# A change to a kernel

A Trainium2 kernel in Tile for eight cores. Each change is traced through the code before it is run; then its result is given, and at the end why.

## The inputs

From the reference program:

~~~python
kernel_name = 'mk_sandwich_d1_jaxref_r8_e04fa8'
_drawn_inputs = setup_float32
def setup_float32(seed: int=0):
    np.random.seed(seed)
    _w = jnp.asarray
    def _L0_attn_setup():
        import jax, jax.numpy as jnp
        import numpy as np
        DIM = 256
        HIDDEN = 256
        HEADS = 4
        HD = HIDDEN // HEADS
        EPS = 1e-06
        BATCH = 4
        SEQ = 256
        key = jax.random.key(0)
        k0, k1, k2, k3 = jax.random.split(key, 4)
        s = 0.02
        x = jax.random.normal(k0, (BATCH, SEQ, DIM), dtype=jnp.float32)
        W_in = jax.random.normal(k1, (HIDDEN, DIM), dtype=jnp.float32) * s
        W_gate = jax.random.normal(k2, (4 * HIDDEN, HIDDEN), dtype=jnp.float32) * s
        b_gate = jnp.zeros((4 * HIDDEN,), dtype=jnp.float32)
        rms_w = jnp.ones((HD,), dtype=jnp.float32)
        W_out = jax.random.normal(k3, (DIM, HIDDEN), dtype=jnp.float32) * s
        return {'x': x, 'W_in': W_in, 'W_gate': W_gate, 'b_gate': b_gate, 'rms_w': rms_w, 'W_out': W_out}
    _L0_attn_in = _L0_attn_setup()
    def _L0_ffn_setup():
        import jax, jax.numpy as jnp
        import numpy as np
        ALPHA = 1.702
        LIMIT = 7.0
        TOP_K = 4
        B, S, H = (1, 128, 256)
        E, D = (16, 256)
        key = jax.random.key(0)
        ks = jax.random.split(key, 7)
        s = 0.02
        return {'hidden_states': jax.random.normal(ks[0], (B, S, H), dtype=jnp.float32), 'router_weight': jax.random.normal(ks[1], (E, H), dtype=jnp.float32) * s, 'router_bias': jax.random.normal(ks[2], (E,), dtype=jnp.float32) * s, 'gate_up_proj': jax.random.normal(ks[3], (E, H, 2 * D), dtype=jnp.float32) * s, 'gate_up_proj_bias': jax.random.normal(ks[4], (E, 2 * D), dtype=jnp.float32) * s, 'down_proj': jax.random.normal(ks[5], (E, D, H), dtype=jnp.float32) * s, 'down_proj_bias': jax.random.normal(ks[6], (E, H), dtype=jnp.float32) * s}
    _L0_ffn_in = _L0_ffn_setup()
    _d = {'L0_attn_x': _L0_attn_in['x'], 'L0_attn_W_in': _L0_attn_in['W_in'], 'L0_attn_W_gate': _L0_attn_in['W_gate'], 'L0_attn_b_gate': _L0_attn_in['b_gate'], 'L0_attn_rms_w': _L0_attn_in['rms_w'], 'L0_attn_W_out': _L0_attn_in['W_out'], 'L0_ffn_router_weight': _L0_ffn_in['router_weight'], 'L0_ffn_router_bias': _L0_ffn_in['router_bias'], 'L0_ffn_gate_up_proj': _L0_ffn_in['gate_up_proj'], 'L0_ffn_gate_up_proj_bias': _L0_ffn_in['gate_up_proj_bias'], 'L0_ffn_down_proj': _L0_ffn_in['down_proj'], 'L0_ffn_down_proj_bias': _L0_ffn_in['down_proj_bias']}
    _x0 = _d['L0_attn_x']
    _d['L0_attn_x'] = jax.random.normal(jax.random.fold_in(jax.random.key(0), 1), (16, 256, 256), dtype=_x0.dtype)
    del _x0
    return _d
def setup_float32(seed=0):
    import zlib
    import numpy as np
    out = dict(_drawn_inputs(seed))
    spreads = {'L0_attn_b_gate': (0.0, 0.1), 'L0_attn_rms_w': (1.0, 0.2)}
    factors = {}
    for name, (base, spread) in spreads.items():
        noise = np.random.default_rng([zlib.crc32(name.encode()), seed]).standard_normal(out[name].shape)
        drawn = base * np.exp(spread * noise) if base else spread * noise
        out[name] = jnp.asarray(drawn.astype(out[name].dtype))
    for name, factor in factors.items():
        out[name] = (out[name] * factor).astype(out[name].dtype)
    return out
def setup_inputs():
    return {k: jnp.asarray(v).astype(jnp.bfloat16) for k, v in setup_float32(0).items()}
~~~

## The kernel

This version passes the check below. Lines that stand in the diff are not repeated here, as marked.

~~~python
from concourse import mybir, bass
from concourse.masks import make_identity
import math
dt = mybir.dt
# ... lines 5 to 13 stand in the diff
    nc = tc.nc
    V, S, G, T, D = nc.vector, nc.scalar, nc.gpsimd, nc.tensor, nc.sync
    c7 = 11.914 / (1.0 + math.exp(-11.914))
    with (
# ... lines 18 to 28 stand in the diff
        def gbank(dtype=F32, n=512):
            return pg.tile([128, n], dtype, name="gu", tag="gu")
        x_src = ins["L0_attn_x"][:].rearrange("b (p n) d -> b p n d", p=128)
# ... lines 32 to 54 stand in the diff
        V.memset(ho32[64:128, 1:2], 1.0 / 64)
        hones = cp.tile([128, 2], F32R, name="hones")
        V.tensor_copy(hones[:], ho32[:])
        on32 = cp.tile([1, 128], F32, name="on32")
# ... lines 59 to 141 stand in the diff
            gv = gub[:].rearrange("e (kd p two) -> e two kd p", kd=2, two=2)
            for gu in range(2):
# ... lines 144 to 355 stand in the diff
~~~

## The check

Each version is built for the chip and then run in the instruction-level simulator with its race detector on. The run must end, and the outputs must be finite and agree with the reference within bounds. A version can fail by a data race, a semaphore race, a deadlock, NaN or inf, wrong values, a read of memory that it has not written, or a refusal by the build. The simulator fills memory that was never written with NaN and refuses most reads of bytes that still belong to an earlier tile. Tile gives a tile its slot at its first write; tiles of one tag take their slots in the order in which the code first writes them, while other ready work may be reordered; a deadlock over slots is found when the kernel is built.

## Change 1, to the kernel above

~~~diff
--- before.py
+++ after.py
@@ -5,9 +5,11 @@
 AF = mybir.ActivationFunctionType
 OP = mybir.AluOpType
 AX = mybir.AxisListType.X
+ET = mybir.EngineType
 BF, F32, F32R = dt.bfloat16, dt.float32, dt.float32r
 E = 16
-LAG = 3
+LAG = 5
+SLAG = 2
 def input_shard_spec():
     return {"L0_attn_x": (("core_a", "core_b", "hbm"), None, None)}
 def kernel(tc, ins, outs):
@@ -18,11 +20,12 @@
         tc.sbuf_pool(name="const", bufs=1) as cp,
         tc.sbuf_pool(name="wts", bufs=1) as wp,
         tc.sbuf_pool(name="act", bufs=1) as ap,
-        tc.sbuf_pool(name="moe", bufs=6) as mp,
+        tc.sbuf_pool(name="moe", bufs=8) as mp,
         tc.tile_pool(name="dram", bufs=1, space=bass.MemoryType.DRAM) as dp,
         tc.psum_pool(name="pa", bufs=3) as pa,
         tc.psum_pool(name="pg", bufs=4) as pg,
         tc.psum_pool(name="po", bufs=1) as po,
+        tc.manual_schedule(engines={ET.PE, ET.Activation, ET.DVE, ET.Pool, ET.SP}),
     ):
         def abank(dtype=F32, n=512):
             return pa.tile([128, n], dtype, name="at", tag="at")
@@ -32,23 +35,50 @@
         x_sb = [cp.tile([128, 2, 256], BF, name=f"x_sb{b}") for b in range(2)]
         D.dma_start(x_sb[0][:], x_src[0])
         win = cp.tile([128, 2, 256], BF, name="win")
-        D.dma_start(win[:], ins["L0_attn_W_in"][:].rearrange("(k p) d -> p k d", p=128))
-        wg = cp.tile([128, 4, 2, 256], BF, name="wg")
-        wg_src = ins["L0_attn_W_gate"][:].rearrange("(hp two t j) h -> hp two j t h", hp=2, two=2, t=4)
+        S.dma_start(win[:], ins["L0_attn_W_in"][:].rearrange("(k p) d -> p k d", p=128))
+        wg = [cp.tile([128, 4, 256], BF, name=f"wg{i}") for i in range(2)]
+        wg_src = ins["L0_attn_W_gate"][:].rearrange("(i r p) h -> i p r h", i=2, p=128)
+        for i in range(2):
+            D.dma_start(wg[i][:], wg_src[i])
+        wz = cp.tile([128, 512], BF, name="wz")
+        V.memset(wz[:], 0.0)
+        idf = cp.tile([128, 128], F32, name="idf")
+        make_identity(nc, idf[:])
+        small = cp.tile([9, 128], BF, name="small")
+        bg_src = ins["L0_attn_b_gate"][:].rearrange("(hp two t j) -> hp t two j", hp=2, two=2, t=4)
         for hp in range(2):
-            for two in range(2):
-                D.dma_start(wg[64 * two:64 * two + 64, :, hp, :], wg_src[hp, two])
+            G.dma_start(small[4 * hp:4 * hp + 4, :].rearrange("t (two j) -> t two j", two=2), bg_src[hp])
+        rms = ins["L0_attn_rms_w"][:].rearrange("(o j) -> o j", o=1)
+        G.dma_start(small[8:9, :].rearrange("o (two j) -> o two j", two=2), rms.unsqueeze(1).broadcast_to([1, 2, 64]))
         wout = cp.tile([128, 2, 256], BF, name="wout")
         D.dma_start(wout[:], ins["L0_attn_W_out"][:].rearrange("(k p) d -> p k d", p=128))
         D.dma_start(x_sb[1][:], x_src[1])
-        wz = cp.tile([128, 256], BF, name="wz")
-        V.memset(wz[:], 0.0)
-        idf = cp.tile([128, 128], F32, name="idf")
-        make_identity(nc, idf[:])
+        gub = cp.tile([16, 512], BF, name="gub")
+        D.dma_start(gub[:], ins["L0_ffn_gate_up_proj_bias"][:])
+        wr = cp.tile([16, 256], BF, name="wr")
+        D.dma_start(wr[:], ins["L0_ffn_router_weight"][:])
+        br = cp.tile([1, 16], BF, name="br")
+        D.dma_start(br[:], ins["L0_ffn_router_bias"][:].rearrange("(o e) -> o e", o=1))
+        db = cp.tile([16, 256], BF, name="db")
+        D.dma_start(db[:], ins["L0_ffn_down_proj_bias"][:])
+        wgu, wd = [], []
+        gu_src = ins["L0_ffn_gate_up_proj"][:].rearrange("e (k p) n -> e p k n", p=128)
+        d_src = ins["L0_ffn_down_proj"][:].rearrange("e (k p) n -> e p k n", p=128)
+        for e in range(E):
+            a = wp.tile([128, 2, 512], BF, name=f"wgu{e}")
+            D.dma_start(a[:], gu_src[e])
+            b = wp.tile([128, 2, 256], BF, name=f"wd{e}")
+            D.dma_start(b[:], d_src[e])
+            wgu.append(a)
+            wd.append(b)
+        S.preload_act_table_set("exp_and_others")
         idb = cp.tile([128, 128], BF, name="idb")
         V.tensor_copy(idb[:], idf[:])
         idr = cp.tile([128, 128], F32R, name="idr")
         V.tensor_copy(idr[:], idf[:])
+        cen = cp.tile([128, 2, 128], F32R, name="cen")
+        V.tensor_scalar(cen[:, 0, :], idf[:], -1.0 / 256, None, op0=OP.add)
+        V.tensor_scalar(cen[:, 1, :], idf[:], 0.0, -1.0 / 256, op0=OP.mult, op1=OP.add)
         ho32 = cp.tile([128, 2], F32, name="ho32")
         V.memset(ho32[:], 0.0)
         V.memset(ho32[0:64, 0:1], 1.0 / 64)
@@ -59,83 +89,67 @@
         V.memset(on32[:], 1.0)
         ones = cp.tile([1, 128], F32R, name="ones")
         V.tensor_copy(ones[:], on32[:])
+        eps6 = cp.tile([128, 1], F32, name="eps6")
+        V.memset(eps6[:], 1e-6)
         mhalf = cp.tile([128, 8], F32, name="mhalf")
         V.memset(mhalf[:], -0.5)
-        small = cp.tile([9, 128], BF, name="small")
-        bg_src = ins["L0_attn_b_gate"][:].rearrange("(hp two t j) -> hp t two j", hp=2, two=2, t=4)
-        for hp in range(2):
-            G.dma_start(small[4 * hp:4 * hp + 4, :].rearrange("t (two j) -> t two j", two=2), bg_src[hp])
-        rms = ins["L0_attn_rms_w"][:].rearrange("(o j) -> o j", o=1)
-        G.dma_start(small[8:9, 0:64], rms)
-        G.dma_start(small[8:9, 64:128], rms)
-        gub = cp.tile([16, 512], BF, name="gub")
-        G.dma_start(gub[:], ins["L0_ffn_gate_up_proj_bias"][:])
-        wr = cp.tile([16, 256], BF, name="wr")
-        G.dma_start(wr[:], ins["L0_ffn_router_weight"][:])
-        br = cp.tile([1, 16], BF, name="br")
-        G.dma_start(br[:], ins["L0_ffn_router_bias"][:].rearrange("(o e) -> o e", o=1))
-        db = cp.tile([16, 256], BF, name="db")
-        G.dma_start(db[:], ins["L0_ffn_down_proj_bias"][:])
-        wgu, wd = [], []
-        gu_src = ins["L0_ffn_gate_up_proj"][:].rearrange("e (k p) n -> e p k n", p=128)
-        d_src = ins["L0_ffn_down_proj"][:].rearrange("e (k p) n -> e p k n", p=128)
-        for e in range(E):
-            a = wp.tile([128, 2, 512], BF, name=f"wgu{e}")
-            D.dma_start(a[:], gu_src[e])
-            b = wp.tile([128, 2, 256], BF, name=f"wd{e}")
-            D.dma_start(b[:], d_src[e])
-            wgu.append(a)
-            wd.append(b)
-        def rsqrt(out, src, eps, shape, nm):
-            t = ap.tile(shape, F32, name="vt" + nm)
-            V.tensor_scalar(t[:], src, eps, None, op0=OP.add)
-            n = 1
-            for s in shape[1:]:
-                n *= s
-            G.tensor_tensor(out, t[:], mhalf[:, 0:n], op=OP.pow)
-        def stats(src_of, nm):
+        def warm(n):
+            p = gbank()
+            for i in range(n):
+                T.matmul(p[:], wz[:, 0:128], wz[:], start=True, stop=True)
+        def stats(src_of, nm, rdt=F32):
             mv = ap.tile([128, 2, 2], F32, name="mv" + nm)
-            for n in range(2):
-                st = ap.tile([128, 6], F32, name=f"st{nm}{n}")
-                V.bn_stats(st[:], src_of(n))
-                V.bn_aggr(mv[:, n, :], st[:])
-            rs = ap.tile([128, 2], F32, name="rs" + nm)
-            rsqrt(rs[:], mv[:, :, 1], 1e-5, [128, 2], nm)
+            st = [ap.tile([128, 6], F32, name=f"st{nm}{n}") for n in range(2)]
+            for n in range(2):
+                V.bn_stats(st[n][:], src_of(n))
+            for n in range(2):
+                V.bn_aggr(mv[:, n, :], st[n][:])
+            rs = ap.tile([128, 2], rdt, name="rs" + nm)
+            t = ap.tile([128, 2], F32, name="vt" + nm)
+            V.tensor_scalar(t[:], mv[:, :, 1], 1e-5, None, op0=OP.add)
+            G.tensor_tensor(rs[:], t[:], mhalf[:, 0:2], op=OP.pow)
             return mv, rs
-        p = gbank()
-        for i in range(14):
-            T.matmul(p[:, 0:256], wz[:, 0:128], wz[:], start=True, stop=True)
         winT = cp.tile([128, 2, 256], F32R, name="winT")
+        wcT = cp.tile([128, 2, 256], F32R, name="wcT")
         woutT = cp.tile([128, 2, 256], F32R, name="woutT")
-        wgT = cp.tile([128, 2, 8, 128], F32R, name="wgT")
+        wgT = cp.tile([128, 2, 4, 4, 64], F32R, name="wgT")
         sv = cp.tile([128, 9], F32, name="sv")
         svh = cp.tile([128, 9], F32, name="svh")
         wrT = cp.tile([128, 2, 16], F32R, name="wrT")
         brr = cp.tile([1, 16], F32R, name="brr")
         bgate = cp.tile([128, 2, 16], F32, name="bgate")
         bup = cp.tile([128, 2, 16], F32, name="bup")
-        def prep_win():
+        def prep_win_t():
             p = gbank(BF, 1024)
             for k in range(2):
                 for m in range(2):
                     T.transpose(p[:, (k * 2 + m) * 128:(k * 2 + m + 1) * 128], win[:, m, k * 128:(k + 1) * 128], idb[:])
-            S.activation(winT[:].rearrange("p k h -> p (k h)"), p[:, 0:512], AF.Copy)
-        def prep_wg(k):
+            V.tensor_copy(winT[:].rearrange("p k h -> p (k h)"), p[:, 0:512])
+        def prep_win_c():
+            p = gbank()
+            for kd in range(2):
+                for k in range(2):
+                    T.matmul(p[:, kd * 256:(kd + 1) * 256], cen[:, 0 if k == kd else 1, :], winT[:, k, :], start=(k == 0), stop=(k == 1))
+            V.tensor_copy(wcT[:].rearrange("p k h -> p (k h)"), p[:])
+        def prep_wg(k, eng):
             p = gbank(BF, 1024)
-            for m in range(8):
-                T.transpose(p[:, m * 128:(m + 1) * 128], wg[:, m // 2, m % 2, k * 128:(k + 1) * 128], idb[:])
-            S.activation(wgT[:, k].rearrange("p m j -> p (m j)"), p[:], AF.Copy)
+            for r in range(8):
+                T.transpose(p[:, r * 128:(r + 1) * 128], wg[r // 4][:, r % 4, k * 128:(k + 1) * 128], idb[:])
+            src = p[:].rearrange("p (q t j) -> p t q j", q=4, t=4)
+            if eng is S:
+                S.activation(wgT[:, k], src, AF.Copy)
+            else:
+                V.tensor_copy(wgT[:, k], src)
         def prep_sv():
             p = gbank(BF, 1024)
             T.transpose(p[:, 0:9], small[:], idb[0:9, 0:9])
             V.tensor_copy(sv[:], p[:, 0:9])
             V.tensor_scalar(svh[:], sv[:], 0.5, None, op0=OP.mult)
-        def prep_rest():
-            p = gbank(BF, 1024)
+        def prep_rest_pe():
+            p1 = gbank(BF, 1024)
             for k in range(2):
                 for m in range(2):
-                    T.transpose(p[:, (k * 2 + m) * 128:(k * 2 + m + 1) * 128], wout[:, m, k * 128:(k + 1) * 128], idb[:])
-            V.tensor_scalar(woutT[:].rearrange("p k h -> p (k h)"), p[:, 0:512], 0.5, None, op0=OP.mult)
+                    T.transpose(p1[:, (k * 2 + m) * 128:(k * 2 + m + 1) * 128], wout[:, m, k * 128:(k + 1) * 128], idb[:])
             p = gbank(BF, 1024)
             for k in range(2):
                 T.transpose(p[:, k * 16:(k + 1) * 16], wr[:, k * 128:(k + 1) * 128], idb[0:16, 0:16])
@@ -144,212 +158,283 @@
                 for kd in range(2):
                     o = 32 + (gu * 2 + kd) * 16
                     T.transpose(p[:, o:o + 16], gv[:, gu, kd, :], idb[0:16, 0:16])
+            return p1, p
+        def prep_rest_v(p1, p):
+            V.tensor_scalar(woutT[:].rearrange("p k h -> p (k h)"), p1[:, 0:512], 0.5, None, op0=OP.mult)
             V.tensor_copy(wrT[:].rearrange("p k e -> p (k e)"), p[:, 0:32])
             V.tensor_scalar(bgate[:].rearrange("p k e -> p (k e)"), p[:, 32:64], 1.702, None, op0=OP.mult)
             V.tensor_scalar(bup[:].rearrange("p k e -> p (k e)"), p[:, 64:96], 1.0, None, op0=OP.add)
             V.tensor_copy(brr[:], br[:])
-        x1s, zbs, scTs, sbcs = [None, None], [None, None], [None, None], [None, None]
-        def attn(b):
+        class B:
+            pass
+        bs = [B(), B()]
+        for b in range(2):
+            s = bs[b]
             t_ = f"_{b}"
-            x = x_sb[b]
-            mv1, rs1 = stats(lambda n: x[:, n, :], "1" + t_)
-            if b == 0:
-                prep_win()
-                prep_wg(0)
-                prep_wg(1)
-                prep_sv()
-            yield
-            xn = ap.tile([128, 2, 256], F32, name="xn" + t_)
-            p = abank()
-            for n in range(2):
-                V.tensor_scalar(xn[:, n, :], x[:, n, :], mv1[:, n, 0:1], rs1[:, n:n + 1], op0=OP.subtract, op1=OP.mult)
+            s.t_ = t_
+            s.x = x_sb[b]
+            s.xT = ap.tile([128, 2, 256], F32R, name="xT" + t_)
+            s.R = ap.tile([128, 256], F32, name="R" + t_)
+            s.xpT = ap.tile([128, 2, 256], F32R, name="xpT" + t_)
+            for nm in ("gf", "gi", "gc", "go", "c"):
+                setattr(s, nm, ap.tile([128, 2, 256], F32, name=nm + t_))
+            s.c2 = ap.tile([128, 2, 256], F32R, name="c2" + t_)
+            s.rx = ap.tile([128, 2, 4, 64], F32R, name="rx" + t_)
+            s.hT = ap.tile([128, 2, 256], F32R, name="hT" + t_)
+            s.x1 = ap.tile([128, 2, 256], F32, name="x1" + t_)
+            s.sh = ap.tile([128, 2], F32, name="sh" + t_)
+            s.xn = ap.tile([128, 2, 256], F32, name="xn" + t_)
+            s.zb = ap.tile([128, 2, 256], BF, name="zb" + t_)
+            s.zr = ap.tile([128, 2, 256], F32R, name="zr" + t_)
+            s.lg = ap.tile([128, 2, 16], F32, name="lg" + t_)
+            s.m8 = ap.tile([128, 2, 8], F32, name="m8" + t_)
+            s.ex = ap.tile([128, 2, 16], F32, name="ex" + t_)
+            s.den = ap.tile([128, 2, 16], F32, name="den" + t_)
+            s.sm = ap.tile([128, 2], F32, name="sm" + t_)
+            s.scT = ap.tile([16, 256], BF, name="scT" + t_)
+            s.scr = dp.tile([16, 256], BF, name="scr" + t_)
+            s.sbc = [ap.tile([128, 4, 256], BF, name=f"sbc{q}" + t_) for q in range(4)]
+        def s_xT(s):
+            p = abank(BF, 1024)
             for k in range(2):
                 for n in range(2):
-                    T.transpose(p[:, k * 256 + n * 128:k * 256 + (n + 1) * 128], xn[:, n, k * 128:(k + 1) * 128], idf[:])
-            xnT = ap.tile([128, 2, 256], F32R, name="xnT" + t_)
-            V.tensor_copy(xnT[:].rearrange("p k (t n) -> p k n t", n=2), p[:].rearrange("p (k n t) -> p k n t", k=2, n=2))
-            yield
+                    T.transpose(p[:, k * 256 + n * 128:k * 256 + (n + 1) * 128], s.x[:, n, k * 128:(k + 1) * 128], idb[:])
+            S.activation(s.xT[:].rearrange("p k (t n) -> p k n t", n=2), p[:, 0:512].rearrange("p (k n t) -> p k n t", k=2, n=2), AF.Copy)
+        def s_ln1(s):
+            s.mv1, s.rs1 = stats(lambda n: s.x[:, n, :], "1" + s.t_, F32R)
+        def s_R(s):
             p = abank()
+            for n in range(2):
+                T.matmul(p[:, n * 128:(n + 1) * 128], s.rs1[:, n:n + 1].broadcast_to([128, 128]), idr[:], start=True, stop=True)
+            S.activation(s.R[:].rearrange("p (t n) -> p n t", n=2), p[:, 0:256].rearrange("p (n t) -> p n t", n=2), AF.Copy)
+        def s_xp_mm(s):
+            s.pxp = abank()
             for m in range(2):
                 for k in range(2):
-                    T.matmul(p[:, m * 256:(m + 1) * 256], winT[:, k, m * 128:(m + 1) * 128], xnT[:, k, :], start=(k == 0), stop=(k == 1))
-            xpT = ap.tile([128, 2, 256], F32R, name="xpT" + t_)
-            V.tensor_copy(xpT[:].rearrange("p k t -> p (k t)"), p[:])
-            yield
-            def gate(t):
-                p = abank()
-                for hp in range(2):
-                    for k in range(2):
-                        T.matmul(p[:, hp * 256:(hp + 1) * 256], wgT[:, k, t * 2 + hp, :], xpT[:, k, :], start=(k == 0), stop=(k == 1))
-                return p
-            gf = ap.tile([128, 2, 256], F32, name="gf" + t_)
-            gi = ap.tile([128, 2, 256], F32, name="gi" + t_)
-            gc = ap.tile([128, 2, 256], F32, name="gc" + t_)
-            go = ap.tile([128, 2, 256], F32, name="go" + t_)
-            c = ap.tile([128, 2, 256], F32, name="c" + t_)
-            c2 = ap.tile([128, 2, 256], F32R, name="c2" + t_)
-            pf, pi, pc = gate(1), gate(0), gate(3)
-            pm = None
+                    T.matmul(s.pxp[:, m * 256:(m + 1) * 256], wcT[:, k, m * 128:(m + 1) * 128], s.xT[:, k, :], start=(k == 0), stop=(k == 1))
+        def s_xp(s):
+            V.tensor_tensor(s.xpT[:], s.pxp[:].rearrange("p (m t) -> p m t", m=2), s.R[:].unsqueeze(1).broadcast_to([128, 2, 256]), op=OP.mult)
+        def s_gate_mm(s, t):
+            p = gbank()
             for hp in range(2):
-                sl = slice(hp * 256, (hp + 1) * 256)
-                S.activation(gf[:, hp, :], pf[:, sl], AF.Tanh, scale=0.5, bias=svh[:, hp * 4 + 1:hp * 4 + 2])
-                S.activation(gc[:, hp, :], pc[:, sl], AF.Tanh, bias=sv[:, hp * 4 + 3:hp * 4 + 4])
-                S.activation(gi[:, hp, :], pi[:, sl], AF.Exp, bias=sv[:, hp * 4:hp * 4 + 1])
-            for hp in range(2):
-                V.tensor_scalar(gf[:, hp, :], gf[:, hp, :], 0.5, 0.5, op0=OP.mult, op1=OP.add)
-                V.tensor_tensor(gi[:, hp, :], gi[:, hp, :], gc[:, hp, :], op=OP.mult)
-                V.tensor_tensor_scan(c[:, hp, :], gf[:, hp, :], gi[:, hp, :], 0.0, op0=OP.mult, op1=OP.add)
-                V.tensor_tensor(c2[:, hp, :], c[:, hp, :], c[:, hp, :], op=OP.mult)
-                if hp == 0:
-                    yield
-            po_ = gate(2)
-            for hp in range(2):
-                S.activation(go[:, hp, :], po_[:, hp * 256:(hp + 1) * 256], AF.Tanh, scale=0.5, bias=svh[:, hp * 4 + 2:hp * 4 + 3])
-            if b == 0:
-                prep_rest()
-            yield
+                for k in range(2):
+                    T.matmul(p[:, hp * 256:(hp + 1) * 256], wgT[:, k, t, 2 * hp:2 * hp + 2, :].rearrange("p q j -> p (q j)"), s.xpT[:, k, :], start=(k == 0), stop=(k == 1))
+            return p
+        def s_gates(s):
+            s.pf, s.pc, s.pi = s_gate_mm(s, 1), s_gate_mm(s, 3), s_gate_mm(s, 0)
+            s.po = s_gate_mm(s, 2)
+        def s_gact(s, hp):
+            sl = slice(hp * 256, (hp + 1) * 256)
+            S.activation(s.gf[:, hp, :], s.pf[:, sl], AF.Tanh, scale=0.5, bias=svh[:, hp * 4 + 1:hp * 4 + 2])
+            S.activation(s.gc[:, hp, :], s.pc[:, sl], AF.Tanh, bias=sv[:, hp * 4 + 3:hp * 4 + 4])
+            S.activation(s.gi[:, hp, :], s.pi[:, sl], AF.Exp, bias=sv[:, hp * 4:hp * 4 + 1])
+            G.tensor_scalar(s.gf[:, hp, :], s.gf[:, hp, :], 0.5, 0.5, op0=OP.mult, op1=OP.add)
+        def s_oact(s, hp):
+            S.activation(s.go[:, hp, :], s.po[:, hp * 256:(hp + 1) * 256], AF.Tanh, scale=0.5, bias=svh[:, hp * 4 + 2:hp * 4 + 3])
+        def s_scan(s, hp):
+            V.tensor_tensor(s.gi[:, hp, :], s.gi[:, hp, :], s.gc[:, hp, :], op=OP.mult)
+            V.tensor_tensor_scan(s.c[:, hp, :], s.gf[:, hp, :], s.gi[:, hp, :], 0.0, op0=OP.mult, op1=OP.add)
+        def s_c2(s, hp):
+            S.activation(s.c2[:, hp, :], s.c[:, hp, :], AF.Square)
+        def s_cn(s, hp):
             pm = abank()
-            for hp in range(2):
-                for n in range(2):
-                    T.matmul(pm[:, hp * 4 + n * 2:hp * 4 + n * 2 + 2], c2[:, hp, n::2], hones[:], start=True, stop=True)
-            rc = ap.tile([128, 2, 4], F32, name="rc" + t_)
-            rx = ap.tile([128, 2, 4, 64], F32R, name="rx" + t_)
-            for hp in range(2):
-                rsqrt(rc[:, hp, :], pm[:, hp * 4:hp * 4 + 4], 1e-6, [128, 4], f"c{hp}" + t_)
-                V.tensor_copy(rx[:, hp], rc[:, hp, :].unsqueeze(2).broadcast_to([128, 4, 64]))
-            yield
+            for n in range(2):
+                T.matmul(pm[:, n * 2:n * 2 + 2], s.c2[:, hp, n::2], hones[:], start=True, stop=True)
+            vt = ap.tile([128, 4], F32, name=f"vtc{hp}" + s.t_)
+            rc = ap.tile([128, 4], F32, name=f"rc{hp}" + s.t_)
+            S.activation(vt[:], pm[:, 0:4], AF.Identity, bias=eps6[:])
+            G.tensor_tensor(rc[:], vt[:], mhalf[:, 0:4], op=OP.pow)
+            V.tensor_copy(s.rx[:, hp], rc[:].unsqueeze(2).broadcast_to([128, 4, 64]))
             pr = abank()
-            for hp in range(2):
-                for n in range(2):
-                    T.matmul(pr[:, hp * 256 + n * 128:hp * 256 + (n + 1) * 128],
-                             rx[:, hp, 2 * n:2 * n + 2, :].rearrange("p a j -> p (a j)"), idr[:], start=True, stop=True)
-            hT = ap.tile([128, 2, 256], F32R, name="hT" + t_)
-            for hp in range(2):
-                cv = c[:, hp, :].rearrange("p (t n) -> p n t", n=2)
-                V.tensor_tensor(cv, cv, pr[:, hp * 256:(hp + 1) * 256].rearrange("p (n t) -> p n t", n=2), op=OP.mult)
-                S.activation(c[:, hp, :], c[:, hp, :], AF.Tanh, scale=sv[:, 8:9])
-                V.scalar_tensor_tensor(hT[:, hp, :], go[:, hp, :], 1.0, c[:, hp, :], op0=OP.add, op1=OP.mult)
-            yield
-            p = abank()
-            for n in range(2):
-                for k in range(2):
-                    T.matmul(p[:, n * 256:(n + 1) * 256], hT[:, k, n::2], woutT[:, k, :], start=(k == 0), stop=(k == 1))
-            mv2, rs2 = stats(lambda n: p[:, n * 256:(n + 1) * 256], "2" + t_)
-            yield
-            x1 = ap.tile([128, 2, 256], F32, name="x1" + t_)
-            x1s[b] = x1
-            for n in range(2):
-                V.tensor_scalar(x1[:, n, :], p[:, n * 256:(n + 1) * 256], mv2[:, n, 0:1], rs2[:, n:n + 1], op0=OP.subtract, op1=OP.mult)
-                V.tensor_tensor(x1[:, n, :], x1[:, n, :], x[:, n, :], op=OP.add)
-            mv3, rs3 = stats(lambda n: x1[:, n, :], "3" + t_)
-            yield
-            for n in range(2):
-                V.tensor_scalar(xn[:, n, :], x1[:, n, :], mv3[:, n, 0:1], rs3[:, n:n + 1], op0=OP.subtract, op1=OP.mult)
-            p = abank()
+            for n in range(2):
+                T.matmul(pr[:, n * 128:(n + 1) * 128],
+                         s.rx[:, hp, 2 * n:2 * n + 2, :].rearrange("p a j -> p (a j)"), idr[:], start=True, stop=True)
+            cv = s.c[:, hp, :].rearrange("p (t n) -> p n t", n=2)
+            V.tensor_tensor(cv, cv, pr[:, 0:256].rearrange("p (n t) -> p n t", n=2), op=OP.mult)
+        def s_tanh(s, hp):
+            S.activation(s.c[:, hp, :], s.c[:, hp, :], AF.Tanh, scale=sv[:, 8:9])
+            V.scalar_tensor_tensor(s.hT[:, hp, :], s.go[:, hp, :], 1.0, s.c[:, hp, :], op0=OP.add, op1=OP.mult)
+        def s_out(s):
+            s.pao = [abank(), abank()]
             for k in range(2):
                 for n in range(2):
-                    T.transpose(p[:, k * 256 + n * 128:k * 256 + (n + 1) * 128], xn[:, n, k * 128:(k + 1) * 128], idf[:])
-            zb = ap.tile([128, 2, 256], BF, name="zb" + t_)
-            zr = ap.tile([128, 2, 256], F32R, name="zr" + t_)
-            zbs[b] = zb
-            V.tensor_copy(zb[:].rearrange("p k t -> p (k t)"), p[:])
-            S.activation(zr[:].rearrange("p k t -> p (k t)"), p[:], AF.Copy)
-            yield
+                    T.matmul(s.pao[n][:, 0:256], s.hT[:, k, n::2], woutT[:, k, :], start=(k == 0), stop=(k == 1))
+            s.mv2, s.rs2 = stats(lambda n: s.pao[n][:, 0:256], "2" + s.t_)
+        def s_x1(s):
+            for n in range(2):
+                V.scalar_tensor_tensor(s.x1[:, n, :], s.pao[n][:, 0:256], s.rs2[:, n:n + 1], s.x[:, n, :], op0=OP.mult, op1=OP.add)
+            s.mv3, s.rs3 = stats(lambda n: s.x1[:, n, :], "3" + s.t_)
+            V.tensor_tensor(s.sh[:], s.mv2[:, :, 0], s.rs2[:], op=OP.mult)
+        def s_z(s):
+            for n in range(2):
+                V.tensor_scalar(s.xn[:, n, :], s.x1[:, n, :], s.mv3[:, n, 0:1], s.rs3[:, n:n + 1], op0=OP.subtract, op1=OP.mult)
+            p = [abank(), abank()]
+            for n in range(2):
+                for k in range(2):
+                    T.transpose(p[k][:, n * 128:(n + 1) * 128], s.xn[:, n, k * 128:(k + 1) * 128], idf[:])
+            V.tensor_copy(s.zb[:, 0, :], p[0][:, 0:256])
+            S.activation(s.zb[:, 1, :], p[1][:, 0:256], AF.Copy)
+            V.tensor_copy(s.zr[:, 0, :], p[0][:, 0:256])
+            S.activation(s.zr[:, 1, :], p[1][:, 0:256], AF.Copy)
+        def s_router(s):
             p = abank()
             for n in range(2):
                 o = p[:, n * 16:(n + 1) * 16]
                 for k in range(2):
-                    T.matmul(o, zr[:, k, n * 128:(n + 1) * 128], wrT[:, k, :], start=(k == 0), stop=False)
+                    T.matmul(o, s.zr[:, k, n * 128:(n + 1) * 128], wrT[:, k, :], start=(k == 0), stop=False)
                 T.matmul(o, ones[:], brr[:], start=False, stop=True)
-            lg = ap.tile([128, 2, 16], F32, name="lg" + t_)
-            V.tensor_copy(lg[:].rearrange("p n e -> p (n e)"), p[:, 0:32])
-            m8 = ap.tile([128, 2, 8], F32, name="m8" + t_)
-            for n in range(2):
-                V.max(m8[:, n, :], lg[:, n, :])
-            ex = ap.tile([128, 2, 16], F32, name="ex" + t_)
-            V.tensor_tensor(ex[:], lg[:], m8[:, :, 0:1].broadcast_to([128, 2, 16]), op=OP.subtract)
-            S.activation(ex[:], ex[:], AF.Exp)
-            V.tensor_tensor(lg[:], lg[:], m8[:, :, 3:4].broadcast_to([128, 2, 16]), op=OP.is_ge)
-            V.tensor_tensor(ex[:], ex[:], lg[:], op=OP.mult)
-            sm = ap.tile([128, 2], F32, name="sm" + t_)
-            V.tensor_reduce(sm[:], ex[:], op=OP.add, axis=AX)
-            V.reciprocal(sm[:], sm[:])
-            V.tensor_tensor(ex[:], ex[:], sm[:].unsqueeze(2).broadcast_to([128, 2, 16]), op=OP.mult)
-            yield
+            V.tensor_copy(s.lg[:].rearrange("p n e -> p (n e)"), p[:, 0:32])
+            for n in range(2):
+                V.max(s.m8[:, n, :], s.lg[:, n, :])
+            V.tensor_tensor(s.ex[:], s.lg[:], s.m8[:, :, 0:1].broadcast_to([128, 2, 16]), op=OP.subtract)
+            S.activation(s.ex[:], s.ex[:], AF.Tanh, scale=0.5)
+            V.tensor_tensor(s.lg[:], s.lg[:], s.m8[:, :, 3:4].broadcast_to([128, 2, 16]), op=OP.is_ge)
+        def s_score(s):
+            V.tensor_scalar(s.den[:], s.ex[:], -1.0, 1.0, op0=OP.mult, op1=OP.add)
+            V.scalar_tensor_tensor(s.ex[:], s.ex[:], 1.0, s.lg[:], op0=OP.add, op1=OP.mult)
+            V.reciprocal(s.den[:], s.den[:])
+            V.tensor_tensor(s.ex[:], s.ex[:], s.den[:], op=OP.mult)
+            V.tensor_reduce(s.sm[:], s.ex[:], op=OP.add, axis=AX)
+            V.reciprocal(s.sm[:], s.sm[:])
+            V.tensor_tensor(s.ex[:], s.ex[:], s.sm[:].unsqueeze(2).broadcast_to([128, 2, 16]), op=OP.mult)
+        def s_bc(s):
             p = abank()
             for n in range(2):
-                T.transpose(p[0:16, n * 128:(n + 1) * 128], ex[:, n, :], idf[:])
-            scT = ap.tile([16, 256], BF, name="scT" + t_)
-            scTs[b] = scT
-            V.tensor_copy(scT[:], p[0:16, 0:256])
-            scr = dp.tile([16, 256], BF, name="scr" + t_)
-            D.dma_start(scr[:], scT[:])
-            sbc = ap.tile([128, 16, 256], BF, name="sbc" + t_)
-            sbcs[b] = sbc
+                T.transpose(p[0:16, n * 128:(n + 1) * 128], s.ex[:, n, :], idf[:])
+            V.tensor_copy(s.scT[:], p[0:16, 0:256])
+            D.dma_start(s.scr[:], s.scT[:])
             for q in range(4):
-                D.dma_start(sbc[:, q * 4:(q + 1) * 4, :], scr[q * 4:(q + 1) * 4, :].partition_broadcast(128))
-            yield
-        def ffn(b):
-            zb, sbc, scT = zbs[b], sbcs[b], scTs[b]
-            acc = po.tile([128, 2, 256], F32, name="acc", tag="acc")
-            pend = []
-            def down(e, a):
-                if e == 0:
-                    for n in range(2):
-                        T.matmul(acc[:, n, :], scT[:, n * 128:(n + 1) * 128], db[:], start=(n == 0), stop=False, skip_group_check=True)
+                D.dma_start(s.sbc[q][:], s.scr[q * 4:(q + 1) * 4, :].partition_broadcast(128))
+        def down(s, e, a):
+            if e == 0:
+                s.acc = po.tile([128, 2, 256], F32, name="acc", tag="acc")
                 for n in range(2):
+                    T.matmul(s.acc[:, n, :], s.scT[:, n * 128:(n + 1) * 128], db[:], start=(n == 0), stop=False, skip_group_check=True)
+            for n in range(2):
+                for k in range(2):
+                    T.matmul(s.acc[:, n, :], a[:, k, n * 128:(n + 1) * 128], wd[e][:, k, :],
+                             start=False, stop=(e == E - 1 and k == 1), skip_group_check=True)
+        pend, pre = [], []
+        def score(s, e, g):
+            a = mp.tile([128, 2, 256], BF, name="a", tag="a")
+            G.tensor_tensor(a[:], g[:], s.sbc[e // 4][:, e % 4:e % 4 + 1, :].broadcast_to([128, 2, 256]), op=OP.mult)
+            pend.append((s, e, a))
+        def expert(s, e, flush=False, hold=False):
+            w = wgu[e][:].rearrange("p k (c two) -> p k two c", two=2)
+            pt = []
+            for gu in range(2):
+                p = gbank()
+                for m in range(2):
                     for k in range(2):
-                        T.matmul(acc[:, n, :], a[:, k, n * 128:(n + 1) * 128], wd[e][:, k, :],
-                                 start=False, stop=(e == E - 1 and k == 1), skip_group_check=True)
-            for e in range(E):
-                w = wgu[e][:].rearrange("p k (c two) -> p k two c", two=2)
-                pt = []
-                for gu in range(2):
-                    p = gbank()
-                    for m in range(2):
-                        for k in range(2):
-                            T.matmul(p[:, m * 256:(m + 1) * 256], w[:, k, gu, m * 128:(m + 1) * 128], zb[:, k, :], start=(k == 0), stop=(k == 1))
-                    pt.append(p)
-                g = mp.tile([128, 2, 256], BF, name="g", tag="g")
-                u = mp.tile([128, 2, 256], BF, name="u", tag="u")
-                for m in range(2):
-                    S.activation(g[:, m, :], pt[0][:, m * 256:(m + 1) * 256], AF.Silu, scale=1.702, bias=bgate[:, m, e:e + 1])
-                S.activation(u[:, 0, :], pt[1][:, 0:256], AF.Identity, bias=bup[:, 0, e:e + 1])
-                V.tensor_scalar(u[:, 1, :], pt[1][:, 256:512], bup[:, 1, e:e + 1], 8.0, op0=OP.add, op1=OP.min)
-                V.tensor_scalar(u[:], u[:], 8.0, -6.0, op0=OP.min, op1=OP.max)
-                V.tensor_scalar(g[:], g[:], c7, 1.0 / 1.702, op0=OP.min, op1=OP.mult)
-                V.tensor_tensor(g[:], g[:], u[:], op=OP.mult)
-                a = mp.tile([128, 2, 256], BF, name="a", tag="a")
-                G.tensor_tensor(a[:], g[:], sbc[:, e:e + 1, :].broadcast_to([128, 2, 256]), op=OP.mult)
-                pend.append((e, a))
-                if len(pend) > LAG:
-                    down(*pend.pop(0))
-                yield
-            while pend:
+                        T.matmul(p[:, m * 256:(m + 1) * 256], w[:, k, gu, m * 128:(m + 1) * 128], s.zb[:, k, :], start=(k == 0), stop=(k == 1))
+                pt.append(p)
+            g = mp.tile([128, 2, 256], BF, name="g", tag="g")
+            u = mp.tile([128, 2, 256], BF, name="u", tag="u")
+            for m in range(2):
+                S.activation(g[:, m, :], pt[0][:, m * 256:(m + 1) * 256], AF.Silu, scale=1.702, bias=bgate[:, m, e:e + 1])
+            S.activation(u[:, 0, :], pt[1][:, 0:256], AF.Identity, bias=bup[:, 0, e:e + 1])
+            V.tensor_scalar(g[:], g[:], c7, 1.0 / 1.702, op0=OP.min, op1=OP.mult)
+            V.tensor_scalar(u[:, 1, :], pt[1][:, 256:512], bup[:, 1, e:e + 1], 8.0, op0=OP.add, op1=OP.min)
+            V.tensor_scalar(u[:], u[:], 8.0, -6.0, op0=OP.min, op1=OP.max)
+            V.tensor_tensor(g[:], g[:], u[:], op=OP.mult)
+            pre.append((s, e, g))
+            while len(pre) > (0 if flush else SLAG):
+                score(*pre.pop(0))
+            while len(pend) > (0 if flush else LAG - SLAG) and not hold:
                 down(*pend.pop(0))
-            yield acc
-        def finish(b, acc):
-            t_ = f"_{b}"
-            mv4, rs4 = stats(lambda n: acc[:, n, :], "4" + t_)
+        def finish(s, b):
+            t_ = s.t_
+            mv4, rs4 = stats(lambda n: s.acc[:, n, :], "4" + t_)
             y = ap.tile([128, 2, 256], F32, name="y" + t_)
             ob = ap.tile([128, 512], BF, name="ob" + t_)
-            for n in range(2):
-                V.tensor_scalar(y[:, n, :], acc[:, n, :], mv4[:, n, 0:1], rs4[:, n:n + 1], op0=OP.subtract, op1=OP.mult)
-                V.tensor_tensor(ob[:, n * 256:(n + 1) * 256], y[:, n, :], x1s[b][:, n, :], op=OP.add)
+            dd = ap.tile([128, 2], F32, name="dd" + t_)
+            V.tensor_tensor(dd[:], mv4[:, :, 0], rs4[:], op=OP.mult)
+            V.tensor_tensor(dd[:], dd[:], s.sh[:], op=OP.add)
+            for n in range(2):
+                V.scalar_tensor_tensor(y[:, n, :], s.acc[:, n, :], rs4[:, n:n + 1], s.x1[:, n, :], op0=OP.mult, op1=OP.add)
+                V.tensor_scalar(ob[:, n * 256:(n + 1) * 256], y[:, n, :], dd[:, n:n + 1], None, op0=OP.subtract)
             every = ap.tile([128, 8, 512], BF, name="every" + t_)
             with tc.collective(replica_groups=[list(range(8))], shared_outs=[every[:]], sems=1) as cc:
                 (recv,) = cc.sems
                 cc.remote_dma_broadcast_einops(every[:], ob[:], remote_sem=recv, repeat="R p f -> S p R f")
                 cc.wait_inc(recv, 16, acquire=[every[:]])
             D.dma_start(outs[0][:].rearrange("(r b) (p n) d -> b p r (n d)", b=2, p=128)[b], every[:])
-        for _ in attn(0):
-            pass
-        a1 = attn(1)
-        for acc in ffn(0):
-            next(a1, None)
-        for _ in a1:
-            pass
-        finish(0, acc)
-        for acc in ffn(1):
-            pass
-        finish(1, acc)
+        a, c = bs
+        warm(5)
+        s_xT(a)
+        s_ln1(a)
+        prep_win_t()
+        prep_wg(0, S)
+        prep_win_c()
+        s_xp_mm(a)
+        s_R(a)
+        prep_wg(1, S)
+        s_xp(a)
+        prep_sv()
+        s_gates(a)
+        s_gact(a, 0)
+        s_xT(c)
+        s_ln1(c)
+        s_gact(a, 1)
+        s_scan(a, 0)
+        s_c2(a, 0)
+        s_oact(a, 0)
+        s_oact(a, 1)
+        s_scan(a, 1)
+        s_cn(a, 0)
+        s_c2(a, 1)
+        s_R(c)
+        s_xp_mm(c)
+        p1, p2 = prep_rest_pe()
+        s_xp(c)
+        s_cn(a, 1)
+        s_tanh(a, 0)
+        s_gates(c)
+        prep_rest_v(p1, p2)
+        s_tanh(a, 1)
+        s_out(a)
+        s_gact(c, 0)
+        s_gact(c, 1)
+        s_x1(a)
+        s_oact(c, 0)
+        s_oact(c, 1)
+        s_z(a)
+        expert(a, 0)
+        s_router(a)
+        expert(a, 1)
+        s_score(a)
+        s_bc(a)
+        expert(a, 2)
+        s_scan(c, 0)
+        expert(a, 3)
+        s_scan(c, 1)
+        s_c2(c, 0)
+        expert(a, 4)
+        s_c2(c, 1)
+        expert(a, 5)
+        s_cn(c, 0)
+        expert(a, 6)
+        s_cn(c, 1)
+        expert(a, 7)
+        s_tanh(c, 0)
+        s_tanh(c, 1)
+        expert(a, 8)
+        s_out(c)
+        expert(a, 9)
+        s_x1(c)
+        expert(a, 10)
+        s_z(c)
+        expert(a, 11)
+        s_router(c)
+        expert(a, 12)
+        s_score(c)
+        s_bc(c)
+        for e in range(13, 16):
+            expert(a, e)
+        for e in range(5):
+            expert(c, e)
+        finish(a, 0)
+        expert(c, 5, hold=True)
+        for e in range(6, 16):
+            expert(c, e, flush=(e == 15))
+        finish(c, 1)
~~~

### Trace

1. Hunks in order.
   - Constants: `LAG` 3 to 5, new `SLAG = 2`, new `ET`.
   - Pools: `moe` 6 to 8 slots per tag, plus `tc.manual_schedule` over five engines.
   - Loads: reordered; `wg` becomes two [128,4,256] tiles; `wz` widens to 512; `small` row 8 comes from one broadcast DMA.
   - Constants: `cen`, `eps6`.
   - Helpers: `warm`, `stats` with `rdt`, `wcT`, and `wgT` as [128,2,4,4,64].
   - Attention: generators become stage functions over `bs`; LN1 is folded into `wcT` and `R`; gates move from tag "at" to "gu"; LN2's mean is deferred to `sh`; the softmax uses Tanh.
   - FFN: shared `pre` and `pend` queues, `hold`, `flush`, and a hand-written order at the end.

2. Space. Bytes per partition are summed with 32-byte padding.
   - const is about 29,920 (`wgT` 8192; `wg` 4096; `x_sb`, `winT`, `wcT` and `woutT` 2048 each; the rest small).
   - wts is 16 × 3072 = 49,152.
   - moe is 3 tags × 8 × 1024 = 24,576.
   - act per batch is about 49,920 (`sbc` 8192, `every` 8192, the five gate and cell tiles 10,240, the remaining tiles about 23,300), or 99,840 for two.
   - The total is 203,488. The Trainium skill's SBUF page gives about 208 KiB usable, 212,992, so about 9.5 KB remain. PSUM is 3 + 4 + 1 = 8 banks, all of them.

3. Do the "gu" slots deadlock under a fixed order?
   - Writes run: warm, win_t, wg0, win_c, wg1, sv, then pf, pc, pi, po of batch a. Each early tile has its reader in the same function, and warm has none.
   - `prep_rest_pe` then takes two banks after `s_oact(a, 1)`. `s_gates(c)` is written before `prep_rest_v(p1, p2)` frees them. pf and pc of c take the other two banks; pi must wait for p1's reader.
   - That reader is on VectorE, behind `s_xp(c)`, `s_cn(a, 1)` and `s_tanh(a, 0)`. Their TensorE producers, `s_R(c)`, `s_xp_mm(c)` and the two matmul groups of `s_cn(a, 1)` among them, are all ahead of `s_gates(c)` on TensorE.
   - VectorE can therefore reach `V.tensor_scalar(woutT...` and the four `wrT`/`bgate`/`bup` reads while TensorE waits. There is no cycle. `s_out(a)` needs `woutT` later, in the same direction.

4. Do the three "at" slots suffice?
   - `pxp` of a is held across `s_R`: with `s_xT`, three tiles, and `s_xp` drains it.
   - `s_R(c)` and `s_xp_mm(c)` follow pm and pr of `s_cn(a, 0)`; the readers of pm and pr do not wait on the later writers.
   - `s_out` holds two until `s_x1`. `s_z` needs two, and `s_x1(a)` is written before it, waiting only on `s_out` and its own pow. For c, `s_x1(c)` comes before `s_z(c)` too, with no "at" tile between. Closed.

5. Does `acc`, with one slot, survive the overlap of batches?
   - Number the experts 0 to 31. After expert j, scores reach j−2 and `len(pend) > LAG - SLAG` leaves three, so downs reach j−5. First trips: expert 2 scores 0, and expert 5 downs 0.
   - Expert 20 (`expert(c, 4)`) downs 15, the last of a, and `finish(a, 0)` follows.
   - Expert 21 has `hold=True`: pend is 16 to 19 and nothing is downed. Expert 22 scores 20 and downs 16 and 17, opening c's `acc` after a's readers are written.
   - Expert 31 flushes both queues, so down(c, 15) precedes `finish(c, 1)`. Peak pend is 5 against 8 "a" slots, and at most three "g" tiles await scoring.

6. Are reads ahead of their writes anywhere?
   - Score 0 runs in expert 2, after `s_bc(a)`; score 16 runs in expert 18, after `s_bc(c)`, placed behind expert 12.
   - `scT` for down 0 is written before expert 2. `bgate` and `bup` come from `prep_rest_v`, before `expert(a, 0)`; `s.zb` comes from `s_z(a)`.
   - `svh` and `sv` precede `s_gact`. `s_scan(c, hp)` reads `gf`, `gi` and `gc`, written by `s_gact(c, ...)`.
   - `small` is filled by three DMAs: rows 0 to 7, then row 8 over 2 × 64 columns.

7. Is the weight layout right? A `W_gate` row is hp·512 + two·256 + t·64 + j. Block r of 128 rows lands at columns r·128, so `"p (q t j) -> p t q j"` with q = 2·hp + two decodes it. `wgT[:, k, t, 2 * hp:2 * hp + 2, :]` gives the 128 columns (two, j), matching `sv`.

8. Is folded LN1 equal?
   - `cen` holds I − 1/256 on the diagonal block and −1/256 off it. `wcT` is thus `winT` minus its mean over d, so `wcT`ᵀ x equals W(x − mean).
   - `R[p, t]` comes from a broadcast `rs1` against `idr`: each output row is rs1 by token. Both `xT` and `R` interleave as `(t n)` with n inner, matching token 2p + n.
   - The stationary operand has step 0; the tensor engine page's column-step range includes zero, and `rs1` is F32R like `idr`.
   - In `prep_win_c` the kd=1 start clears the whole bank's bits, but kd=0's accumulation is already finished and its data stays.

9. Are LN2 and the output equal? `x1` is ao·rs2 + x, missing −mean2·rs2, a per-token constant that LN3 removes. `dd` is mean4·rs4 + `sh`, subtracted once in `ob`. This restores both means.

10. Is the Tanh softmax equal? With t = tanh(x/2) and x ≤ 0, (1 + t)/(1 − t) = exp(x), and `den` is at least 1. The mask in `lg` is written before `s_score` multiplies by it. No zero division: the top entry contributes 1.

11. Are operands legal? GpSimd gets `gf`, `mhalf`, `vt`, `g` and `s.sbc`, all in SBUF. `s_xp` and `s_x1` take one PSUM tensor each. In-place `s.c` passes from ScalarE Square to VectorE multiply to ScalarE Tanh as tracked dependencies. `s_z` splits its transposes into two banks, with VectorE reading one and ScalarE the other.

12. Could the collective stall inside the batch-c experts? Every core runs the same order; the broadcast precedes `cc.wait_inc`, and `ob` depends only on batch a's finished `acc`. `every` has a separate name per batch. The wait cannot depend on a later expert.

13. Weighing. No fault stands. The riskiest access is pi of `s_gates(c)` taking p1's bank; it closes because `prep_rest_v` sits on VectorE behind nothing that needs a later TensorE instruction. What remains is the manual scheduler and the F32R output of the GpSimd pow, on which the Trainium skill says nothing contrary. The forecast is a pass.

Verdict before the run: it passes the check (chance of passing: 80 in 100).

### Result

The version passed the check.

## Why change 1 passed

A near version read memory that it had not written, or went out of bounds:

~~~text
concourse.bass_interp.WorkerFailure: Worker process crashed during simulation: 1 (exit code 1), 2 (exit code 1), 3 (exit code 1), 4 (exit code 1), 5 (exit code 1), 6 (exit code 1), 7 (exit code 1), 8 (exit code 1)
Worker 1 raised RuntimeError: Attempt to read data for sbuf tensor sbc0_0_269 (id: 92) accessed memory that's uninitialized
(The other workers' errors are in this exception's `raised`, and on stderr.)
~~~

From that version to this one:

~~~diff
--- before.py
+++ after.py
@@ -10,4 +10,5 @@
 E = 16
 LAG = 5
+SLAG = 2
 def input_shard_spec():
     return {"L0_attn_x": (("core_a", "core_b", "hbm"), None, None)}
@@ -314,5 +315,9 @@
                     T.matmul(s.acc[:, n, :], a[:, k, n * 128:(n + 1) * 128], wd[e][:, k, :],
                              start=False, stop=(e == E - 1 and k == 1), skip_group_check=True)
-        pend = []
+        pend, pre = [], []
+        def score(s, e, g):
+            a = mp.tile([128, 2, 256], BF, name="a", tag="a")
+            G.tensor_tensor(a[:], g[:], s.sbc[e // 4][:, e % 4:e % 4 + 1, :].broadcast_to([128, 2, 256]), op=OP.mult)
+            pend.append((s, e, a))
         def expert(s, e, flush=False, hold=False):
             w = wgu[e][:].rearrange("p k (c two) -> p k two c", two=2)
@@ -333,8 +338,8 @@
             V.tensor_scalar(u[:], u[:], 8.0, -6.0, op0=OP.min, op1=OP.max)
             V.tensor_tensor(g[:], g[:], u[:], op=OP.mult)
-            a = mp.tile([128, 2, 256], BF, name="a", tag="a")
-            G.tensor_tensor(a[:], g[:], s.sbc[e // 4][:, e % 4:e % 4 + 1, :].broadcast_to([128, 2, 256]), op=OP.mult)
-            pend.append((s, e, a))
-            while len(pend) > (0 if flush else LAG) and not hold:
+            pre.append((s, e, g))
+            while len(pre) > (0 if flush else SLAG):
+                score(*pre.pop(0))
+            while len(pend) > (0 if flush else LAG - SLAG) and not hold:
                 down(*pend.pop(0))
         def finish(s, b):
~~~

The place that could break most easily is the GpSimd read of `s.sbc`. The main sequence calls `expert(a, 0)` and `expert(a, 1)` before `s_bc(a)`, whose `D.dma_start(s.sbc[q][:], ...)` is the only writer of those tiles.

In the near version, `expert` issued `G.tensor_tensor(a[:], g[:], s.sbc[e // 4]...)` itself. Expert 0 therefore read batch 0's first quarter with no write ahead of it in the code. The message names `sbc0_0`, that tile, as uninitialized. It does not name the instruction. Only experts 0 and 1 stand before `s_bc(a)`, both read this tile, and expert 0's multiply comes first in the code.

The passing version queues `(s, e, g)` in `pre` and scores only `while len(pre) > (0 if flush else SLAG)`. With `SLAG = 2`, experts 0 and 1 leave one and two entries. Expert 2 makes three and scores expert 0, and `s_bc(a)` stands just before `expert(a, 2)`. Batch c has a wide margin: `s_bc(c)` follows `expert(a, 12)`, and its first score falls in `expert(c, 2)`.

The kernel before the change was protected because `attn(0)` ran to its end before `ffn(0)` began. The deciding rule, that memory must be written before it is read, comes from the check and the message; the order comes from the code.

The trace in hindsight. The forecast was right. Step 6 decided it: "Score 0 runs in expert 2, after `s_bc(a)`". The closing step ranked the p1 bank as riskiest instead.

False steps:
- Step 2: "The total is 203,488" is wrong; act is 49,952 per batch, which makes 203,552, still under 212,992.
- Step 3: "the four `wrT`/`bgate`/`bup` reads" is wrong; three instructions read that bank, and `brr` reads `br`.
- Step 5: "Peak pend is 5" is wrong; three are left after expert 30 and the flush scores three more, so the peak is 6, under 8 slots.
- Step 12: "`ob` depends only on batch a's finished `acc`" is too narrow; `ob` also needs `s.x1` and `s.sh`. Both belong to batch a and are written earlier, so the conclusion stands.

The pass settles the doubts of step 13, the manual schedule and the F32R pow output, for the build and simulator; a chip was not run. It also settles the step-0 stationary operand of step 8, where the cited column-step range did not: that range is a condition for fast weight load, not a rule of what a matmul accepts.

To carry over. When consumer stages are hoisted ahead of the stage that produces one of their operands, count the trips of the deferral queue and check that the first popped read stands after the producer's write in code order.
